# A change to a kernel

A Trainium2 kernel in Tile. Each change is traced through the code before it is run; then its result is given, and at the end why.

## The kernel

This version passes the check below.

~~~python
import math
from contextlib import ExitStack
import concourse.bass as bass
import concourse.tile as tile
from concourse import mybir
from concourse.masks import make_identity
from concourse._compat import with_exitstack
F32 = mybir.dt.float32
AF = mybir.ActivationFunctionType
ALU = mybir.AluOpType
AX = mybir.AxisListType
PSUM = bass.MemoryType.PSUM
P = 128
EPS = 1e-5
@with_exitstack
def tile_perceiver_layer(
    ctx: ExitStack,
    tc: tile.TileContext,
    x: bass.AP,
    context: bass.AP,
    wqT: bass.AP,
    bq: bass.AP,
    wk: bass.AP,
    bk: bass.AP,
    wvT: bass.AP,
    bv: bass.AP,
    woT: bass.AP,
    bo: bass.AP,
    wlT: bass.AP,
    wrT: bass.AP,
    att_l: bass.AP,
    att_r: bass.AP,
    wfT: bass.AP,
    ln_gamma: bass.AP,
    ln_beta: bass.AP,
    router_wT: bass.AP,
    router_b: bass.AP,
    w1: bass.AP,
    b1: bass.AP,
    w2: bass.AP,
    b2: bass.AP,
    out: bass.AP,
):
    nc = tc.nc
    B, T, D = x.shape
    S = context.shape[1]
    NT = B * T
    NTT = NT // P
    ND = D // P
    H = 8
    HD = D // H
    E = b2.shape[0]
    NP1 = w1.shape[1]
    NP2 = w2.shape[1]
    SB = 512
    NSB = -(-S // SB)
    SCALE = 1.0 / math.sqrt(D / 16)
    xf = x.flatten_outer_dims()
    outf = out.flatten_outer_dims()
    const = ctx.enter_context(tc.tile_pool(name="const", bufs=1))
    stream = ctx.enter_context(tc.tile_pool(name="stream", bufs=2))
    small = ctx.enter_context(tc.tile_pool(name="small", bufs=4))
    work = ctx.enter_context(tc.tile_pool(name="work", bufs=2))
    ident = const.tile([P, P], F32, name="ident")
    make_identity(nc, ident)
    eps = const.tile([P, 1], F32, name="eps")
    nc.vector.memset(eps, EPS)
    xs = const.tile([P, NTT, D], F32, name="xs")
    nc.sync.dma_start(out=xs, in_=xf.rearrange("(t p) d -> p t d", p=P))
    def load_cols(src, name):
        t = const.tile([P, src.shape[1]], F32, name=name)
        nc.scalar.dma_start(out=t, in_=src)
        return t
    def load_rows(src, name):
        t = const.tile([P, src.shape[0]], F32, name=name)
        nc.scalar.dma_start(out=t, in_=src.partition_broadcast(P))
        return t
    bq_sb = load_cols(bq, "bq_sb")
    bk_sb = load_cols(bk, "bk_sb")
    bv_sb = load_cols(bv, "bv_sb")
    b1_sb = load_cols(b1, "b1_sb")
    bo_sb = load_rows(bo, "bo_sb")
    gamma_sb = load_rows(ln_gamma, "gamma_sb")
    beta_sb = load_rows(ln_beta, "beta_sb")
    attl_sb = load_rows(att_l, "attl_sb")
    attr_sb = load_rows(att_r, "attr_sb")
    rb_sb = load_rows(router_b, "rb_sb")
    b2_sb = const.tile([E, D], F32, name="b2_sb")
    nc.scalar.dma_start(out=b2_sb, in_=b2)
    rw_sb = const.tile([P, ND, E], F32, name="rw_sb")
    nc.scalar.dma_start(out=rw_sb, in_=router_wT)
    same = const.tile([P, P], F32, name="same")
    nc.gpsimd.memset(same, 0.0)
    for i in range(P // T):
        nc.gpsimd.memset(same[i * T : (i + 1) * T, i * T : (i + 1) * T], 1.0)
    stacked = const.tile([P, T], F32, name="stacked")
    nc.vector.tensor_tensor(stacked, ident[:, 0:T], ident[:, T : 2 * T], ALU.add)
    before = const.tile([P, E, E], F32, name="before")
    nc.gpsimd.memset(before, 0.0)
    for e in range(1, E):
        nc.gpsimd.memset(before[:, e, 0:e], 1.0)
    hT = const.tile([P, ND, NT], F32, name="hT")
    gates = const.tile([P, NTT, E], F32, name="gates")
    def layernorm(dst, src):
        stats = small.tile([P, 6], F32, tag="stats", name="stats")
        mv = small.tile([P, 2], F32, tag="mv", name="mv")
        rstd = small.tile([P, 1], F32, tag="rstd", name="rstd")
        nc.vector.bn_stats(out=stats, in_=src)
        nc.vector.bn_aggr(out=mv, in_=stats)
        nc.scalar.activation(rstd, mv[:, 1:2], AF.Sqrt, bias=eps)
        nc.vector.reciprocal(rstd, rstd)
        nc.vector.tensor_scalar(dst, src, mv[:, 0:1], rstd, ALU.subtract, ALU.mult)
    with ExitStack() as attn:
        wpool = attn.enter_context(tc.tile_pool(name="wpool", bufs=3))
        ps = attn.enter_context(tc.tile_pool(name="ps", bufs=2, space=PSUM))
        def load_weight(src, eng):
            t = wpool.tile([P, ND, D], F32, tag="w", name="w")
            eng.dma_start(out=t, in_=src.rearrange("(k p) e -> p k e", p=P))
            return t
        def transpose_tile(dst, src, t):
            tr = ps.tile([P, ND, P], F32, tag="tr", name="tr")
            for k in range(ND):
                nc.tensor.transpose(tr[:, k, :], src[:, k * P : (k + 1) * P], ident)
            nc.vector.tensor_copy(dst[:, :, t * P : (t + 1) * P], tr)
        def project_T(dst, w, src, bias):
            for m in range(ND):
                mm = ps.tile([P, NT], F32, tag="mm", name="mm", bufs=3)
                for k in range(ND):
                    nc.tensor.matmul(
                        mm,
                        w[:, k, m * P : (m + 1) * P],
                        src[:, k, :],
                        start=(k == 0),
                        stop=(k == ND - 1),
                    )
                if bias is None:
                    nc.vector.tensor_copy(dst[:, m, :], mm)
                else:
                    nc.scalar.activation(
                        dst[:, m, :], mm, AF.Identity, bias=bias[:, m : m + 1]
                    )
        def project(w, src, t):
            mm = ps.tile([P, D], F32, tag="mm", name="mm", bufs=3)
            for k in range(ND):
                nc.tensor.matmul(
                    mm,
                    src[:, k, t * P : (t + 1) * P],
                    w[:, k, :],
                    start=(k == 0),
                    stop=(k == ND - 1),
                )
            return mm
        with ExitStack() as cross:
            cpool = cross.enter_context(tc.tile_pool(name="cpool", bufs=8))
            tpool = cross.enter_context(tc.tile_pool(name="tpool", bufs=2))
            one = cross.enter_context(tc.tile_pool(name="one", bufs=1))
            wq_sb = load_weight(wqT, nc.sync)
            wk_sb = load_weight(wk, nc.sync)
            wv_sb = load_weight(wvT, nc.gpsimd)
            wo_sb = load_weight(woT, nc.gpsimd)
            for t in range(NTT):
                xn = work.tile([P, D], F32, tag="xn", name="xn")
                layernorm(xn, xs[:, t, :])
                transpose_tile(hT, xn, t)
            qT = one.tile([P, ND, NT], F32, tag="qT", name="qT")
            project_T(qT, wq_sb, hT, bq_sb)
            qkT = one.tile([P, ND, NT], F32, tag="qkT", name="qkT")
            project_T(qkT, wk_sb, qT, None)
            qb = one.tile([P, NTT], F32, tag="qb", name="qb")
            qb_ps = ps.tile([P, NTT], F32, tag="sc", name="qb_ps")
            for t in range(NTT):
                for k in range(ND):
                    nc.tensor.matmul(
                        qb_ps[:, t : t + 1],
                        qT[:, k, t * P : (t + 1) * P],
                        bk_sb[:, k : k + 1],
                        start=(k == 0),
                        stop=(k == ND - 1),
                    )
            nc.vector.tensor_scalar(qb, qb_ps, SCALE, None, ALU.mult)
            for t in range(NTT):
                cs = {}
                for j in range(NSB):
                    n = min(SB, S - j * SB)
                    for i in range(2):
                        src = context[2 * t + i, j * SB : j * SB + n, :]
                        if n == SB:
                            c = cpool.tile([P, SB // P, D], F32, tag="c", name="c")
                            nc.sync.dma_start(
                                out=c, in_=src.rearrange("(c p) d -> p c d", p=P)
                            )
                        else:
                            assert n <= P
                            c = cpool.tile([P, 1, D], F32, tag="cl", name="cl", bufs=3)
                            nc.sync.dma_start(out=c[:n, 0, :], in_=src)
                        cs[j, i] = c
                sc = one.tile([P, S], F32, tag="sc", name="sc")
                mx = small.tile([P, NSB], F32, tag="mx", name="mx")
                for j in range(NSB):
                    n = min(SB, S - j * SB)
                    cT = []
                    for i in range(2):
                        ct = tpool.tile([P, ND, SB], F32, tag="cT", name="cT")
                        for k in range(ND):
                            tr = ps.tile([P, SB], F32, tag="tr", name="tr")
                            for c in range(-(-n // P)):
                                w = min(P, n - c * P)
                                nc.tensor.transpose(
                                    tr[:, c * P : c * P + w],
                                    cs[j, i][:w, c, k * P : (k + 1) * P],
                                    ident[:w, :w],
                                )
                            if k % 2:
                                nc.scalar.copy(ct[:, k, :n], tr[:, :n])
                            else:
                                nc.vector.tensor_copy(ct[:, k, :n], tr[:, :n])
                        cT.append(ct)
                    sc_ps = ps.tile([P, SB], F32, tag="sc", name="sc_ps")
                    for k in range(ND):
                        for i in range(2):
                            r = t * P + i * T
                            nc.tensor.matmul(
                                sc_ps[i * T : (i + 1) * T, :n],
                                qkT[:, k, r : r + T],
                                cT[i][:, k, :n],
                                start=(k == 0),
                                stop=(k == ND - 1),
                            )
                    blk = sc[:, j * SB : j * SB + n]
                    nc.scalar.activation(
                        blk, sc_ps[:, :n], AF.Identity, bias=qb[:, t : t + 1], scale=SCALE
                    )
                    nc.vector.tensor_reduce(mx[:, j : j + 1], blk, AX.X, ALU.max)
                nmax = small.tile([P, 1], F32, tag="nmax", name="nmax")
                nc.vector.tensor_reduce(nmax, mx, AX.X, ALU.max, negate=True)
                ssum = small.tile([P, 1], F32, tag="ssum", name="ssum")
                nc.scalar.activation(sc, sc, AF.Exp, bias=nmax, accum_out=ssum)
                rsum = small.tile([P, 1], F32, tag="rsum", name="rsum")
                nc.vector.reciprocal(rsum, ssum)
                av = ps.tile([P, D], F32, tag="mm", name="av", bufs=3)
                for j in range(NSB):
                    n = min(SB, S - j * SB)
                    nch = -(-n // P)
                    tr = ps.tile([P, SB // P, P], F32, tag="tr", name="tr")
                    for c in range(nch):
                        w = min(P, n - c * P)
                        s0 = j * SB + c * P
                        nc.tensor.transpose(tr[:w, c, :], sc[:, s0 : s0 + w], ident)
                    pT = tpool.tile([P, SB // P, P], F32, tag="pT", name="pT")
                    w = min(P, n)
                    nc.vector.tensor_copy(pT[:w, :nch, :], tr[:w, :nch, :])
                    for c in range(nch):
                        for i in range(2):
                            nc.tensor.matmul(
                                av[i * T : (i + 1) * T, :],
                                pT[:w, c, i * T : (i + 1) * T],
                                cs[j, i][:w, c, :],
                                start=(j == 0 and c == 0),
                                stop=(j == NSB - 1 and c == nch - 1),
                            )
                avg = work.tile([P, D], F32, tag="xn", name="avg")
                nc.vector.tensor_scalar(avg, av, rsum, None, ALU.mult)
                transpose_tile(hT, avg, t)
            vT = one.tile([P, ND, NT], F32, tag="qT", name="vT")
            project_T(vT, wv_sb, hT, bv_sb)
            for t in range(NTT):
                mm = project(wo_sb, vT, t)
                nc.gpsimd.tensor_tensor(xs[:, t, :], xs[:, t, :], bo_sb, ALU.add)
                nc.vector.tensor_tensor(xs[:, t, :], mm, xs[:, t, :], ALU.add)
        with ExitStack() as selfa:
            one = selfa.enter_context(tc.tile_pool(name="selfone", bufs=1))
            wide = selfa.enter_context(tc.tile_pool(name="wide", bufs=2))
            probs = [one.tile([P, H, P], F32, tag=f"probs{i}", name=f"probs{i}") for i in range(2)]
            for pr in probs:
                nc.gpsimd.memset(pr, 0.0)
            wl_sb = load_weight(wlT, nc.gpsimd)
            wr_sb = load_weight(wrT, nc.gpsimd)
            wf_sb = load_weight(wfT, nc.gpsimd)
            hs = one.tile([P, NTT, D], F32, tag="hs", name="hs")
            for t in range(NTT):
                layernorm(hs[:, t, :], xs[:, t, :])
                transpose_tile(hT, hs[:, t, :], t)
            def half_score(dst, f, att):
                lk = wide.tile([P, H, HD], F32, tag="lk", name="lk")
                nc.vector.scalar_tensor_tensor(lk, f, 0.01, f, ALU.mult, ALU.max)
                nc.vector.tensor_tensor(
                    lk, lk, att.unsqueeze(1).to_broadcast([P, H, HD]), ALU.mult
                )
                nc.vector.tensor_reduce(dst, lk, AX.X, ALU.add)
            def per_head(a):
                return a.unsqueeze(2).to_broadcast([a.shape[0], H, T])
            for t in range(NTT):
                fl = wide.tile([P, H, HD], F32, tag="fl", name="fl")
                fr = wide.tile([P, H, HD], F32, tag="fr", name="fr")
                nc.scalar.copy(fl.rearrange("p h d -> p (h d)"), project(wl_sb, hT, t))
                nc.scalar.copy(fr.rearrange("p h d -> p (h d)"), project(wr_sb, hT, t))
                sl = small.tile([P, H], F32, tag="sl", name="sl")
                sr = small.tile([P, H], F32, tag="sr", name="sr")
                half_score(sl, fl, attl_sb)
                half_score(sr, fr, attr_sb)
                dg = wide.tile([P, H, T], F32, tag="dg", name="dg")
                nc.vector.tensor_tensor(
                    dg,
                    stacked.unsqueeze(1).to_broadcast([P, H, T]),
                    per_head(sr),
                    ALU.mult,
                )
                srb = ps.tile([P, H, T], F32, tag="sc", name="srb")
                nc.tensor.matmul(srb, same, dg, start=True, stop=True)
                score = wide.tile([P, H, T], F32, tag="score", name="score")
                nc.vector.tensor_tensor(score, srb, per_head(sl), ALU.add)
                mx = small.tile([P, H], F32, tag="mxh", name="mxh")
                nc.vector.tensor_reduce(mx, score, AX.X, ALU.max)
                nc.vector.tensor_tensor(score, score, per_head(mx), ALU.subtract)
                nc.scalar.activation(score, score, AF.Exp)
                ssum = small.tile([P, H], F32, tag="sumh", name="sumh")
                nc.vector.tensor_reduce(ssum, score, AX.X, ALU.add)
                nc.vector.reciprocal(ssum, ssum)
                pr = probs[t % 2]
                for i in range(P // T):
                    r = slice(i * T, (i + 1) * T)
                    nc.vector.tensor_tensor(
                        pr[r, :, i * T : (i + 1) * T],
                        score[r],
                        per_head(ssum[r, :]),
                        ALU.mult,
                    )
                prT = wide.tile([P, H, P], F32, tag="prT", name="prT")
                for g in range(2):
                    tr = ps.tile([P, H // 2, P], F32, tag="tr", name="tr")
                    for c in range(H // 2):
                        nc.tensor.transpose(tr[:, c, :], pr[:, g * (H // 2) + c, :], ident)
                    nc.scalar.copy(prT[:, g * (H // 2) : (g + 1) * (H // 2), :], tr)
                sa_ps = ps.tile([P, ND, P], F32, tag="mm", name="sa_ps", bufs=3)
                for h in range(H):
                    r = (h % 2) * HD
                    nc.tensor.matmul(
                        sa_ps[r : r + HD, h // 2, :],
                        fr[:, h, :],
                        prT[:, h, :],
                        start=True,
                        stop=True,
                    )
                saT = wide.tile([P, ND, P], F32, tag="saT", name="saT")
                nc.scalar.copy(saT, sa_ps)
                y = wide.tile([P, D], F32, tag="y", name="y")
                nc.vector.tensor_tensor(y, project(wf_sb, saT, 0), hs[:, t, :], ALU.add)
                layernorm(y, y)
                nc.gpsimd.tensor_tensor(y, y, gamma_sb, ALU.mult)
                nc.gpsimd.tensor_tensor(y, y, beta_sb, ALU.add)
                nc.vector.tensor_tensor(xs[:, t, :], xs[:, t, :], y, ALU.add)
            for t in range(NTT):
                xn = work.tile([P, D], F32, tag="xn", name="xn")
                layernorm(xn, xs[:, t, :])
                transpose_tile(hT, xn, t)
            lg_ps = ps.tile([P, NTT, E], F32, tag="sc", name="lg_ps")
            for t in range(NTT):
                for k in range(ND):
                    nc.tensor.matmul(
                        lg_ps[:, t, :],
                        hT[:, k, t * P : (t + 1) * P],
                        rw_sb[:, k, :],
                        start=(k == 0),
                        stop=(k == ND - 1),
                    )
            lg = one.tile([P, NTT, E], F32, tag="lg", name="lg")
            nc.vector.tensor_tensor(
                lg, lg_ps, rb_sb.unsqueeze(1).to_broadcast([P, NTT, E]), ALU.add
            )
            rank = one.tile([P, NTT, E], F32, tag="rank", name="rank")
            full = [P, NTT, E, E]
            above = one.tile(full, F32, tag="above", name="above")
            equal = one.tile(full, F32, tag="equal", name="equal")
            other = lg.unsqueeze(2).to_broadcast(full)
            mine = lg.unsqueeze(3).to_broadcast(full)
            nc.vector.tensor_tensor(above, other, mine, ALU.is_gt)
            nc.vector.tensor_tensor(equal, other, mine, ALU.is_equal)
            nc.vector.tensor_tensor(
                equal, equal, before.unsqueeze(1).to_broadcast(full), ALU.mult
            )
            nc.vector.tensor_tensor(above, above, equal, ALU.add)
            nc.vector.tensor_reduce(rank, above, AX.X, ALU.add)
            top = one.tile([P, NTT], F32, tag="top", name="top")
            nc.vector.tensor_reduce(top, lg, AX.X, ALU.max)
            nc.vector.tensor_tensor(
                lg, lg, top.unsqueeze(2).to_broadcast([P, NTT, E]), ALU.subtract
            )
            nc.scalar.activation(lg, lg, AF.Exp)
            nc.vector.scalar_tensor_tensor(lg, rank, 1.5, lg, ALU.is_lt, ALU.mult)
            nc.vector.tensor_reduce(top, lg, AX.X, ALU.add)
            nc.vector.reciprocal(top, top)
            nc.vector.tensor_tensor(
                gates, lg, top.unsqueeze(2).to_broadcast([P, NTT, E]), ALU.mult
            )
            tr = ps.tile([P, NT], F32, tag="tr", name="tr")
            for t in range(NTT):
                nc.tensor.transpose(tr[:E, t * P : (t + 1) * P], gates[:, t, :], ident)
            gatesT = one.tile([E, NT], F32, tag="gatesT", name="gatesT")
            nc.vector.tensor_copy(gatesT, tr[:E, :])
            for t in range(NTT):
                mm = ps.tile([P, D], F32, tag="mm", name="mm", bufs=3)
                nc.tensor.matmul(
                    mm, gatesT[:, t * P : (t + 1) * P], b2_sb, start=True, stop=True
                )
                nc.vector.tensor_tensor(xs[:, t, :], mm, xs[:, t, :], ALU.add)
    with ExitStack() as ffn:
        gpool = ffn.enter_context(tc.tile_pool(name="gpool", bufs=12))
        hps = ffn.enter_context(tc.tile_pool(name="hps", bufs=2, space=PSUM))
        ops = ffn.enter_context(tc.tile_pool(name="ops", bufs=1, space=PSUM))
        PC = w1.shape[4] // (2 * ND * P)
        NC1 = NP1 * PC
        NC2 = NC1 // NP2
        for e in range(E):
            gs = []
            for i in range(NP1):
                w1_sb = stream.tile([P, ND, 2, PC * P], F32, tag="w1", name="w1_sb")
                nc.sync.dma_start(out=w1_sb.rearrange("p a b c -> p (a b c)"), in_=w1[e, i, :, 0, :])
                g = gpool.tile([P, PC, NT], F32, tag="g", name="g")
                for c in range(PC):
                    hp = []
                    for half in range(2):
                        h = hps.tile([P, NT], F32, tag=f"h{half}", name=f"h{half}")
                        for k in range(ND):
                            nc.tensor.matmul(
                                h,
                                w1_sb[:, k, half, c * P : (c + 1) * P],
                                hT[:, k, :],
                                start=(k == 0),
                                stop=(k == ND - 1),
                            )
                        hp.append(h)
                    col = e * 2 * NC1 + i * PC + c
                    nc.scalar.activation(
                        g[:, c, :], hp[0], AF.Silu, bias=b1_sb[:, col : col + 1]
                    )
                    nc.vector.scalar_tensor_tensor(
                        g[:, c, :],
                        hp[1],
                        b1_sb[:, col + NC1 : col + NC1 + 1],
                        g[:, c, :],
                        ALU.add,
                        ALU.mult,
                    )
                gs.append(g)
            os = [ops.tile([P, D], F32, tag=f"o{t}", name=f"o{t}") for t in range(NTT)]
            for i in range(NP2):
                w2_sb = stream.tile([P, NC2, D], F32, tag="w2", name="w2_sb")
                nc.sync.dma_start(out=w2_sb, in_=w2[e, i])
                for c in range(NC2):
                    n = i * NC2 + c
                    for t in range(NTT):
                        nc.tensor.matmul(
                            os[t],
                            gs[n // PC][:, n % PC, t * P : (t + 1) * P],
                            w2_sb[:, c, :],
                            start=(n == 0),
                            stop=(n == NC1 - 1),
                        )
            for t in range(NTT):
                nc.vector.scalar_tensor_tensor(
                    xs[:, t, :],
                    os[t],
                    gates[:, t, e : e + 1],
                    xs[:, t, :],
                    ALU.mult,
                    ALU.add,
                )
                if e == E - 1:
                    nc.sync.dma_start(out=outf[t * P : (t + 1) * P, :], in_=xs[:, t, :])
def _layout(v):
    import numpy as np
    a = {k: np.asarray(x) for k, x in v.items()}
    def cols(b):
        return b.reshape(-1, P).T
    w1, w2 = a["L0_ffn_w1"], a["L0_ffn_w2"]
    E, H2, D = w1.shape
    hid = H2 // 2
    w1p = w1.reshape(E, 2, hid // 256, 256, D // P, P).transpose(0, 2, 5, 4, 1, 3)
    w1p = w1p.reshape(E, hid // 256, P, 1, -1)
    w2p = w2.reshape(E, D, hid // 512, 4, P).transpose(0, 2, 4, 3, 1)
    rw = a["L0_ffn_router_w"].T.reshape(D // P, P, E).transpose(1, 0, 2)
    laid = {
        "x": a["x"],
        "context": a["ctx_1024"],
        "wqT": a["L0_xattn_Wq"].T,
        "bq": cols(a["L0_xattn_bq"]),
        "wk": a["L0_xattn_Wk"],
        "bk": cols(a["L0_xattn_bk"]),
        "wvT": a["L0_xattn_Wv"].T,
        "bv": cols(a["L0_xattn_bv"]),
        "woT": a["L0_xattn_Wo"].T,
        "bo": a["L0_xattn_bo"],
        "wlT": a["L0_attn_Wl"].T,
        "wrT": a["L0_attn_Wr"].T,
        "att_l": a["L0_attn_att_l"].reshape(-1),
        "att_r": a["L0_attn_att_r"].reshape(-1),
        "wfT": a["L0_attn_Wf"].T,
        "ln_gamma": a["L0_attn_ln_gamma"],
        "ln_beta": a["L0_attn_ln_beta"],
        "router_wT": rw,
        "router_b": a["L0_ffn_router_b"],
        "w1": w1p,
        "b1": cols(a["L0_ffn_b1"]),
        "w2": w2p,
        "b2": a["L0_ffn_b2"],
    }
    return {k: np.ascontiguousarray(x) for k, x in laid.items()}
def kernel(**inputs):
    import concourse.bacc as _bacc
    import concourse.tile as _tile
    from concourse import mybir as _mybir
    from concourse.bass_utils import run_bass_kernel_spmd as _run
    nc = _bacc.Bacc("TRN2", target_bir_lowering=False, num_devices=1)
    arrays, args = {}, []
    for name, a in _layout(inputs).items():
        arrays[f"in_{name}_dram"] = a
        args.append(
            nc.dram_tensor(
                f"in_{name}_dram", a.shape, _mybir.dt.from_np(a.dtype), kind="ExternalInput"
            ).ap()
        )
    shape = inputs["x"].shape
    args.append(nc.dram_tensor("out_0_dram", shape, F32, kind="ExternalOutput").ap())
    with _tile.TileContext(nc) as tc:
        tile_perceiver_layer(tc, *args)
    r = _run(nc, [arrays], core_ids=[0])
    return r.results[0]["out_0_dram"]
~~~

## The check

Each version is built for the chip and then run in the instruction-level simulator with its race detector on. The run must end, and the outputs must be finite and agree with the reference within bounds. A version can fail by a data race, a semaphore race, a deadlock, NaN or inf, wrong values, a read of memory that it has not written, or a refusal by the build. The simulator fills memory that was never written with NaN and refuses most reads of bytes that still belong to an earlier tile. Tile gives a tile its slot at its first write; tiles of one tag take their slots in the order in which the code first writes them, while other ready work may be reordered; a deadlock over slots is found when the kernel is built.

## Change 1, to the kernel above

~~~diff
--- before.py
+++ after.py
@@ -58,7 +58,6 @@
     xf = x.flatten_outer_dims()
     outf = out.flatten_outer_dims()
     const = ctx.enter_context(tc.tile_pool(name="const", bufs=1))
-    stream = ctx.enter_context(tc.tile_pool(name="stream", bufs=2))
     small = ctx.enter_context(tc.tile_pool(name="small", bufs=4))
     work = ctx.enter_context(tc.tile_pool(name="work", bufs=2))
     ident = const.tile([P, P], F32, name="ident")
@@ -71,17 +70,14 @@
         t = const.tile([P, src.shape[1]], F32, name=name)
         nc.scalar.dma_start(out=t, in_=src)
         return t
-    def load_rows(src, name):
-        t = const.tile([P, src.shape[0]], F32, name=name)
+    def load_rows(src, name, pool=const):
+        t = pool.tile([P, src.shape[0]], F32, name=name)
         nc.scalar.dma_start(out=t, in_=src.partition_broadcast(P))
         return t
     bq_sb = load_cols(bq, "bq_sb")
     bk_sb = load_cols(bk, "bk_sb")
     bv_sb = load_cols(bv, "bv_sb")
     b1_sb = load_cols(b1, "b1_sb")
-    bo_sb = load_rows(bo, "bo_sb")
-    gamma_sb = load_rows(ln_gamma, "gamma_sb")
-    beta_sb = load_rows(ln_beta, "beta_sb")
     attl_sb = load_rows(att_l, "attl_sb")
     attr_sb = load_rows(att_r, "attr_sb")
     rb_sb = load_rows(router_b, "rb_sb")
@@ -99,8 +95,37 @@
     nc.gpsimd.memset(before, 0.0)
     for e in range(1, E):
         nc.gpsimd.memset(before[:, e, 0:e], 1.0)
-    hT = const.tile([P, ND, NT], F32, name="hT")
-    gates = const.tile([P, NTT, E], F32, name="gates")
+    tri = const.tile([P, P], F32, name="tri")
+    nc.gpsimd.memset(tri, 1.0)
+    nc.gpsimd.affine_select(
+        out=tri, in_=tri, pattern=[[1, P]], compare_op=ALU.is_gt, fill=0.0, base=0,
+        channel_multiplier=-1,
+    )
+    ones = const.tile([P, P], F32, name="ones")
+    nc.gpsimd.memset(ones, 1.0)
+    first = const.tile([P, E], F32, name="first")
+    for e in range(E):
+        nc.gpsimd.memset(first[:, e : e + 1], float(e * NT))
+    masks = const.tile([P, NTT, E], F32, name="masks")
+    place = const.tile([P, NTT, 2], mybir.dt.int32, name="place")
+    weight = const.tile([P, NTT, 2], F32, name="weight")
+    counts = const.tile([1, E], mybir.dt.int32, name="counts")
+    dram = ctx.enter_context(tc.tile_pool(name="dram", bufs=1, space=bass.MemoryType.DRAM))
+    sorted_x = dram.tile([E * NT, D], F32, name="sorted_x")
+    sorted_y = dram.tile([E * NT, D], F32, name="sorted_y")
+    NPAN = NP1 + NP2
+    PAN = w1.shape[4]
+    EARLY, LATE = 3, 13
+    early = ctx.enter_context(tc.tile_pool(name="early", bufs=EARLY))
+    panels = {}
+    def load_panel(n, pool):
+        e, i = divmod(n, NPAN)
+        t = pool.tile([P, PAN], F32, tag="panel", name="panel")
+        src = w1[e, i, :, 0, :] if i < NP1 else w2[e, i - NP1].rearrange("p c d -> p (c d)")
+        nc.sync.dma_start(out=t, in_=src)
+        panels[n] = t
+    for n in range(EARLY):
+        load_panel(n, early)
     def layernorm(dst, src):
         stats = small.tile([P, 6], F32, tag="stats", name="stats")
         mv = small.tile([P, 2], F32, tag="mv", name="mv")
@@ -111,6 +136,20 @@
         nc.vector.reciprocal(rstd, rstd)
         nc.vector.tensor_scalar(dst, src, mv[:, 0:1], rstd, ALU.subtract, ALU.mult)
     with ExitStack() as attn:
+        wide_const = attn.enter_context(tc.tile_pool(name="wide_const", bufs=1))
+        hT = wide_const.tile([P, ND, NT], F32, name="hT")
+        xr = wide_const.tile([P, NTT, D], F32, name="xr")
+        bo_sb = load_rows(bo, "bo_sb", wide_const)
+        gamma_sb = load_rows(ln_gamma, "gamma_sb", wide_const)
+        beta_sb = load_rows(ln_beta, "beta_sb", wide_const)
+        zeros = wide_const.tile([P, D], F32, name="zeros")
+        nc.gpsimd.memset(zeros, 0.0)
+        for e in range(E):
+            for table in (sorted_x, sorted_y):
+                nc.gpsimd.dma_start(
+                    out=table[e * NT : (e + 1) * NT, :].rearrange("(j p) d -> p j d", p=P),
+                    in_=zeros.unsqueeze(1).to_broadcast([P, NTT, D]),
+                )
         wpool = attn.enter_context(tc.tile_pool(name="wpool", bufs=3))
         ps = attn.enter_context(tc.tile_pool(name="ps", bufs=2, space=PSUM))
         def load_weight(src, eng):
@@ -151,7 +190,7 @@
                 )
             return mm
         with ExitStack() as cross:
-            cpool = cross.enter_context(tc.tile_pool(name="cpool", bufs=8))
+            cpool = cross.enter_context(tc.tile_pool(name="cpool", bufs=7))
             tpool = cross.enter_context(tc.tile_pool(name="tpool", bufs=2))
             one = cross.enter_context(tc.tile_pool(name="one", bufs=1))
             wq_sb = load_weight(wqT, nc.sync)
@@ -277,6 +316,7 @@
             wr_sb = load_weight(wrT, nc.gpsimd)
             wf_sb = load_weight(wfT, nc.gpsimd)
             hs = one.tile([P, NTT, D], F32, tag="hs", name="hs")
+            scattered = []
             for t in range(NTT):
                 layernorm(hs[:, t, :], xs[:, t, :])
                 transpose_tile(hT, hs[:, t, :], t)
@@ -349,124 +389,178 @@
                 nc.gpsimd.tensor_tensor(y, y, gamma_sb, ALU.mult)
                 nc.gpsimd.tensor_tensor(y, y, beta_sb, ALU.add)
                 nc.vector.tensor_tensor(xs[:, t, :], xs[:, t, :], y, ALU.add)
-            for t in range(NTT):
-                xn = work.tile([P, D], F32, tag="xn", name="xn")
+                xn = xr[:, t, :]
                 layernorm(xn, xs[:, t, :])
-                transpose_tile(hT, xn, t)
-            lg_ps = ps.tile([P, NTT, E], F32, tag="sc", name="lg_ps")
-            for t in range(NTT):
+                tr = ps.tile([P, ND, P], F32, tag="tr", name="tr")
+                for k in range(ND):
+                    nc.tensor.transpose(tr[:, k, :], xn[:, k * P : (k + 1) * P], ident)
+                rT = wide.tile([P, ND, P], F32, tag="rT", name="rT")
+                nc.vector.tensor_copy(rT, tr)
+                lg_ps = ps.tile([P, E], F32, tag="sc", name="lg_ps")
                 for k in range(ND):
                     nc.tensor.matmul(
-                        lg_ps[:, t, :],
-                        hT[:, k, t * P : (t + 1) * P],
-                        rw_sb[:, k, :],
-                        start=(k == 0),
-                        stop=(k == ND - 1),
-                    )
-            lg = one.tile([P, NTT, E], F32, tag="lg", name="lg")
-            nc.vector.tensor_tensor(
-                lg, lg_ps, rb_sb.unsqueeze(1).to_broadcast([P, NTT, E]), ALU.add
-            )
-            rank = one.tile([P, NTT, E], F32, tag="rank", name="rank")
-            full = [P, NTT, E, E]
-            above = one.tile(full, F32, tag="above", name="above")
-            equal = one.tile(full, F32, tag="equal", name="equal")
-            other = lg.unsqueeze(2).to_broadcast(full)
-            mine = lg.unsqueeze(3).to_broadcast(full)
-            nc.vector.tensor_tensor(above, other, mine, ALU.is_gt)
-            nc.vector.tensor_tensor(equal, other, mine, ALU.is_equal)
-            nc.vector.tensor_tensor(
-                equal, equal, before.unsqueeze(1).to_broadcast(full), ALU.mult
-            )
-            nc.vector.tensor_tensor(above, above, equal, ALU.add)
-            nc.vector.tensor_reduce(rank, above, AX.X, ALU.add)
-            top = one.tile([P, NTT], F32, tag="top", name="top")
-            nc.vector.tensor_reduce(top, lg, AX.X, ALU.max)
-            nc.vector.tensor_tensor(
-                lg, lg, top.unsqueeze(2).to_broadcast([P, NTT, E]), ALU.subtract
-            )
-            nc.scalar.activation(lg, lg, AF.Exp)
-            nc.vector.scalar_tensor_tensor(lg, rank, 1.5, lg, ALU.is_lt, ALU.mult)
-            nc.vector.tensor_reduce(top, lg, AX.X, ALU.add)
-            nc.vector.reciprocal(top, top)
-            nc.vector.tensor_tensor(
-                gates, lg, top.unsqueeze(2).to_broadcast([P, NTT, E]), ALU.mult
-            )
-            tr = ps.tile([P, NT], F32, tag="tr", name="tr")
+                        lg_ps, rT[:, k, :], rw_sb[:, k, :], start=(k == 0), stop=(k == ND - 1)
+                    )
+                lg = small.tile([P, E], F32, tag="lg", name="lg")
+                nc.vector.tensor_tensor(lg, lg_ps, rb_sb, ALU.add)
+                full = [P, E, E]
+                above = small.tile(full, F32, tag="above", name="above")
+                equal = small.tile(full, F32, tag="equal", name="equal")
+                other = lg.unsqueeze(1).to_broadcast(full)
+                mine = lg.unsqueeze(2).to_broadcast(full)
+                nc.vector.tensor_tensor(above, other, mine, ALU.is_gt)
+                nc.vector.tensor_tensor(equal, other, mine, ALU.is_equal)
+                nc.vector.tensor_tensor(equal, equal, before, ALU.mult)
+                nc.vector.tensor_tensor(above, above, equal, ALU.add)
+                rank = small.tile([P, E], F32, tag="rank", name="rank")
+                nc.vector.tensor_reduce(rank, above, AX.X, ALU.add)
+                nc.vector.tensor_scalar(masks[:, t, :], rank, 1.5, None, ALU.is_lt)
+                pos = ps.tile([P, E], F32, tag="sc", name="pos")
+                for u in range(t + 1):
+                    nc.tensor.matmul(
+                        pos, tri if u == t else ones, masks[:, u, :], start=(u == 0), stop=(u == t)
+                    )
+                picks = small.tile([P, 2, E], F32, tag="picks", name="picks")
+                nc.vector.tensor_scalar(picks[:, 0, :], rank, 0.5, None, ALU.is_lt)
+                nc.vector.tensor_scalar(picks[:, 1, :], rank, 1.0, None, ALU.is_equal)
+                top = small.tile([P, 1], F32, tag="top", name="top")
+                nc.vector.tensor_reduce(top, lg, AX.X, ALU.max, negate=True)
+                told = small.tile([P, 2, E], F32, tag="told", name="told")
+                nc.scalar.activation(told[:, 1, :], lg, AF.Exp, bias=top)
+                nc.vector.tensor_tensor(told[:, 1, :], told[:, 1, :], masks[:, t, :], ALU.mult)
+                norm = small.tile([P, 1], F32, tag="norm", name="norm")
+                nc.vector.tensor_reduce(norm, told[:, 1, :], AX.X, ALU.add)
+                nc.vector.reciprocal(norm, norm)
+                nc.vector.tensor_scalar(told[:, 1, :], told[:, 1, :], norm, None, ALU.mult)
+                nc.vector.tensor_tensor(told[:, 0, :], pos, first, ALU.add)
+                both = small.tile([P, 2, 2, E], F32, tag="both", name="both")
+                nc.vector.tensor_tensor(
+                    both,
+                    picks.unsqueeze(2).to_broadcast([P, 2, 2, E]),
+                    told.unsqueeze(1).to_broadcast([P, 2, 2, E]),
+                    ALU.mult,
+                )
+                found = small.tile([P, 2, 2], F32, tag="found", name="found")
+                nc.vector.tensor_reduce(found, both, AX.X, ALU.add)
+                nc.vector.tensor_copy(place[:, t, :], found[:, :, 0])
+                nc.vector.tensor_copy(weight[:, t, :], found[:, :, 1])
+                for c in range(2):
+                    scattered.append(
+                        nc.gpsimd.indirect_dma_start(
+                            out=sorted_x,
+                            out_offset=bass.IndirectOffsetOnAxis(ap=place[:, t, c : c + 1], axis=0),
+                            in_=xn,
+                            in_offset=None,
+                        )
+                    )
+                tg = ps.tile([E, P], F32, tag="tr", name="tg")
+                nc.tensor.transpose(tg, told[:, 1, :], ident)
+                gT = small.tile([E, P], F32, tag="gT", name="gT")
+                nc.scalar.copy(gT, tg)
+                mm = ps.tile([P, D], F32, tag="mm", name="mm", bufs=3)
+                nc.tensor.matmul(mm, gT, b2_sb, start=True, stop=True)
+                nc.vector.tensor_tensor(xs[:, t, :], mm, xs[:, t, :], ALU.add)
+            cnt = ps.tile([1, E], F32, tag="sc", name="cnt")
             for t in range(NTT):
-                nc.tensor.transpose(tr[:E, t * P : (t + 1) * P], gates[:, t, :], ident)
-            gatesT = one.tile([E, NT], F32, tag="gatesT", name="gatesT")
-            nc.vector.tensor_copy(gatesT, tr[:E, :])
-            for t in range(NTT):
-                mm = ps.tile([P, D], F32, tag="mm", name="mm", bufs=3)
                 nc.tensor.matmul(
-                    mm, gatesT[:, t * P : (t + 1) * P], b2_sb, start=True, stop=True
-                )
-                nc.vector.tensor_tensor(xs[:, t, :], mm, xs[:, t, :], ALU.add)
+                    cnt, ones[:, 0:1], masks[:, t, :], start=(t == 0), stop=(t == NTT - 1)
+                )
+            nc.vector.tensor_copy(counts, cnt)
     with ExitStack() as ffn:
-        gpool = ffn.enter_context(tc.tile_pool(name="gpool", bufs=12))
-        hps = ffn.enter_context(tc.tile_pool(name="hps", bufs=2, space=PSUM))
-        ops = ffn.enter_context(tc.tile_pool(name="ops", bufs=1, space=PSUM))
-        PC = w1.shape[4] // (2 * ND * P)
+        late = ffn.enter_context(tc.tile_pool(name="late", bufs=LATE))
+        rows = ffn.enter_context(tc.tile_pool(name="rows", bufs=2))
+        cols = ffn.enter_context(tc.tile_pool(name="cols", bufs=2))
+        gpool = ffn.enter_context(tc.tile_pool(name="gpool", bufs=2))
+        tps = ffn.enter_context(tc.tile_pool(name="tps", bufs=2, space=PSUM))
+        hps = ffn.enter_context(tc.tile_pool(name="hps", bufs=3, space=PSUM))
+        ops = ffn.enter_context(tc.tile_pool(name="ops", bufs=2, space=PSUM))
+        PC = PAN // (2 * ND * P)
         NC1 = NP1 * PC
         NC2 = NC1 // NP2
+        NB = NT // P
+        engines = [mybir.EngineType.PE, mybir.EngineType.Activation, mybir.EngineType.DVE, mybir.EngineType.SP]
+        def load_rows_of(e):
+            r = rows.tile([P, NB, D], F32, tag="r", name="r")
+            nc.scalar.dma_start(
+                out=r, in_=sorted_x[e * NT : (e + 1) * NT, :].rearrange("(j p) d -> p j d", p=P)
+            )
+            return r
+        def turn(r, j):
+            tr = tps.tile([P, ND, P], F32, tag="t", name="t")
+            for k in range(ND):
+                nc.tensor.transpose(tr[:, k, :], r[:, j, k * P : (k + 1) * P], ident)
+            xT = cols.tile([P, ND, P], F32, tag="xT" if j else "x0", name="xT", bufs=3 if j else 2)
+            nc.vector.tensor_copy(xT, tr)
+            return xT
+        def block(e, j, xT, r):
+            g = gpool.tile([P, NC1, P], F32, tag="g", name="g")
+            for n in range(NC1):
+                w = panels[e * NPAN + n // PC].rearrange(
+                    "p (k h c) -> p k h c", k=ND, h=2
+                )
+                h = hps.tile([P, 2, P], F32, tag="h", name="h")
+                for half in range(2):
+                    for k in range(ND):
+                        nc.tensor.matmul(
+                            h[:, half, :],
+                            w[:, k, half, (n % PC) * P : (n % PC + 1) * P],
+                            xT[:, k, :],
+                            start=(k == 0),
+                            stop=(k == ND - 1),
+                        )
+                col = e * 2 * NC1 + n
+                nc.scalar.activation(
+                    g[:, n, :], h[:, 0, :], AF.Silu, bias=b1_sb[:, col : col + 1]
+                )
+                nc.vector.scalar_tensor_tensor(
+                    g[:, n, :],
+                    h[:, 1, :],
+                    b1_sb[:, col + NC1 : col + NC1 + 1],
+                    g[:, n, :],
+                    ALU.add,
+                    ALU.mult,
+                )
+            ahead = turn(r, j + 1) if j + 1 < NB else None
+            o = ops.tile([P, D], F32, tag="o", name="o")
+            for n in range(NC1):
+                w = panels[e * NPAN + NP1 + n // NC2].rearrange("p (c d) -> p c d", c=NC2)
+                nc.tensor.matmul(
+                    o, g[:, n, :], w[:, n % NC2, :], start=(n == 0), stop=(n == NC1 - 1)
+                )
+            y = work.tile([P, D], F32, tag="y", name="y")
+            nc.scalar.copy(y, o)
+            nc.scalar.dma_start(out=sorted_y[e * NT + j * P : e * NT + (j + 1) * P, :], in_=y)
+            if j + 1 < NB:
+                with tc.If(held[e] > (j + 1) * P):
+                    block(e, j + 1, ahead, r)
+        held = [
+            nc.values_load(counts[0:1, e : e + 1], engines=engines, min_val=0, max_val=NT)
+            for e in range(E)
+        ]
+        asked = EARLY
+        r = load_rows_of(0)
+        xT = turn(r, 0)
         for e in range(E):
-            gs = []
-            for i in range(NP1):
-                w1_sb = stream.tile([P, ND, 2, PC * P], F32, tag="w1", name="w1_sb")
-                nc.sync.dma_start(out=w1_sb.rearrange("p a b c -> p (a b c)"), in_=w1[e, i, :, 0, :])
-                g = gpool.tile([P, PC, NT], F32, tag="g", name="g")
-                for c in range(PC):
-                    hp = []
-                    for half in range(2):
-                        h = hps.tile([P, NT], F32, tag=f"h{half}", name=f"h{half}")
-                        for k in range(ND):
-                            nc.tensor.matmul(
-                                h,
-                                w1_sb[:, k, half, c * P : (c + 1) * P],
-                                hT[:, k, :],
-                                start=(k == 0),
-                                stop=(k == ND - 1),
-                            )
-                        hp.append(h)
-                    col = e * 2 * NC1 + i * PC + c
-                    nc.scalar.activation(
-                        g[:, c, :], hp[0], AF.Silu, bias=b1_sb[:, col : col + 1]
-                    )
-                    nc.vector.scalar_tensor_tensor(
-                        g[:, c, :],
-                        hp[1],
-                        b1_sb[:, col + NC1 : col + NC1 + 1],
-                        g[:, c, :],
-                        ALU.add,
-                        ALU.mult,
-                    )
-                gs.append(g)
-            os = [ops.tile([P, D], F32, tag=f"o{t}", name=f"o{t}") for t in range(NTT)]
-            for i in range(NP2):
-                w2_sb = stream.tile([P, NC2, D], F32, tag="w2", name="w2_sb")
-                nc.sync.dma_start(out=w2_sb, in_=w2[e, i])
-                for c in range(NC2):
-                    n = i * NC2 + c
-                    for t in range(NTT):
-                        nc.tensor.matmul(
-                            os[t],
-                            gs[n // PC][:, n % PC, t * P : (t + 1) * P],
-                            w2_sb[:, c, :],
-                            start=(n == 0),
-                            stop=(n == NC1 - 1),
-                        )
-            for t in range(NTT):
+            while asked < min(E * NPAN, e * NPAN + EARLY + LATE):
+                load_panel(asked, early if asked % (EARLY + LATE) < EARLY else late)
+                asked += 1
+            r_next = load_rows_of(e + 1) if e + 1 < E else None
+            xT_next = turn(r_next, 0) if e + 1 < E else None
+            block(e, 0, xT, r)
+            r, xT = r_next, xT_next
+        for t in range(NTT):
+            for c in range(2):
+                y = rows.tile([P, D], F32, tag="back", name="back", bufs=4)
+                nc.gpsimd.indirect_dma_start(
+                    out=y,
+                    out_offset=None,
+                    in_=sorted_y,
+                    in_offset=bass.IndirectOffsetOnAxis(ap=place[:, t, c : c + 1], axis=0),
+                )
                 nc.vector.scalar_tensor_tensor(
-                    xs[:, t, :],
-                    os[t],
-                    gates[:, t, e : e + 1],
-                    xs[:, t, :],
-                    ALU.mult,
-                    ALU.add,
-                )
-                if e == E - 1:
-                    nc.sync.dma_start(out=outf[t * P : (t + 1) * P, :], in_=xs[:, t, :])
+                    xs[:, t, :], y, weight[:, t, c : c + 1], xs[:, t, :], ALU.mult, ALU.add
+                )
+            nc.sync.dma_start(out=outf[t * P : (t + 1) * P, :], in_=xs[:, t, :])
 def _layout(v):
     import numpy as np
     a = {k: np.asarray(x) for k, x in v.items()}
~~~

### Trace

1. The hunks, in order.
- The `stream` pool goes. `load_rows` takes a pool, and `bo_sb`, `gamma_sb`, `beta_sb` move to `wide_const`.
- New constants: `tri`, `ones`, `first`, `masks`, `place`, `weight`, `counts`. New DRAM tiles: `sorted_x`, `sorted_y`. Pool `early` has 3 panels, loaded at once.
- `wide_const` holds `hT`, `xr`, the three rows and `zeros`. DMAs on gpsimd zero both tables.
- `cpool` goes from 8 to 7 slots.
- Routing moves into the self-attention loop: ranks, positions, two scatters per tile, the b2 term, then `counts`.
- The FFN runs on sorted rows, in blocks of 128 under nested `tc.If`. Two gathers per tile then finish `xs`.

2. Shapes. `mm` is [P, D] fp32 in one bank and heads sit at `(h % 2) * HD`, so D = 512, ND = 4, HD = 64, T = 64. `hps` tiles of [P, NT] give NT at most 512; take NTT = 4. `_layout` makes a w1 panel 4·2·256 = 2048 floats and a w2 panel 4·512 = 2048, so both fit PAN and PC = 2. E, hid and S are not printed. The old `gpool` of 12 suggests NP1 = 8, NP2 = 4, and E = 8 is assumed for sums.

3. Does `cpool` with 7 slots hold one t's context? Every `cs[j, i]` lives until the `av` matmuls, so a t needs twice the number of full blocks. Two full blocks need 4 and three need 6; both fit in 7. Four would need 8, and the eighth could never get a slot. S is set by inputs that are not printed. The key is `ctx_1024`, and a length of 1024 plus a tail, or up to 2047, is safe. This is a residual risk, not a finding.

4. Cross-phase space in bytes, with E = 8 and NC1 = 16. `const`: 14880. `early`: 24576. `small`: 4·1792 = 7168. `work`: 8192. `wide_const`: 24576. `wpool`: 24576. `cpool`: 57344 + 6144. `tpool`: 20480. `one`: 16416 + 4S. The sum is 204352 + 4S, against 208 KiB = 212992 as the Trainium skill's SBUF page gives it. S up to about 2100 fits, while an eighth context slot would not, which explains the 7.

5. FFN-phase space. The base is 14880 + 24576 + 7168 + 8192 = 54816. `late`: 13·8192 = 106496. `rows`: 16384 + 8192. `cols`: 4096 + 6144. `gpool`: 2·8192. The total is 212512, which is about 300 below about 212,800. It fits on the assumed sizes, narrowly. PSUM: `tps` 2 + `hps` 3 + `ops` 2 = 7 banks; in attention tr 2 + mm 3 + sc 2 = 7.

6. Is the position right? `affine_select` keeps 1.0 where `-p + i > 0`. `pos[i, e]` is the sum over p of `tri[p, i]·masks[p, e]`, the count of earlier rows only. For t = 0 there is one matmul with start and stop true. For t = 2, u = 0 and 1 use `ones` and u = 2 uses `tri`, one closed group. `first` adds e·NT. Two tokens in one expert never share a place, so scatter indices are unique within each DMA, as the DMA page requires.

7. Are picks and weights right? `other` varies on the last axis and `mine` on the middle one; `before[:, e, 0:e]` breaks ties toward lower e, so ranks 0 and 1 occur once each. `told[:, 1, :]` is exp(lg - max) times the mask over its sum; `top` is negated, so the bias sign is right. `both` is [P, 2, 2, E]; reducing X gives `found[:, c, 0]` as place and `found[:, c, 1]` as weight. Places stay below 4096, exact in fp32 and int32.

8. Are engine and memory rules kept? GpSimd touches only SBUF in the memsets, select and adds. `told[:, 0, :]` has one PSUM input. `tg` is [E, P] from [P, E] with `ident`, valid. `gT` is copied before the b2 matmul. `cnt` is [1, E] from `ones[:, 0:1]`, and `counts` is written before `values_load`.

9. Who owns the scatter source? `xn = xr[:, t, :]` is written once per t, and the later b2 addition changes `xs`, not `xr`. `wide_const` can close only after its readers, since Tile tracks the DMA reads. `hT` is no longer overwritten by the router, and its last readers are the `project` calls.

10. Could `load_rows_of` run before the scatters? `scattered` is appended and never used, which raises the question. Both the zeroing DMA and the scatter name `sorted_x` as output, and the scatter is given the whole table. The read slices that same tile. Tile's access history then orders zero fill, scatter, read, with semaphores. The unused list takes no wait away.

11. Are unwritten rows read? Rows past an expert's count hold zeros, so `turn(r, j + 1)` reads finite values even when the next block is skipped. With a count of 130, blocks 0 and 1 run: the outer block is unconditional and 130 > 128 admits the next. 256 is not passed. Gather places reach offset 129 at most, inside block 1. A count of 128 needs only block 0. The nesting is sound because thresholds grow.

12. Panel slots. e = 0 asks 3..15, all `late`, since `asked % 16 >= 3`. e = 1 asks 16..27: 16, 17, 18 go to `early` over 0, 1, 2, and 19..27 to `late` over 3..11. Those readers are all in expert 0, traced earlier. e = 2 asks 28..39, replacing 12..23 of expert 1. The last expert stops at E·NPAN. Expert e needs up to 12e + 11 and has up to 12e + 15. No cycle forms.

13. Other FFN rings. `r` and `r_next` take 2 slots, `x0` has 2, and `xT` sees at most three turns per expert with 3 slots. `g`, `h`, `o` are consumed within a block. Panel loads and row loads stand outside any `tc.If`. The registers for `held` are loaded on PE, Activation, DVE and SP, covering every engine that a block uses. Pool has no instruction inside.

14. The end. Each gather waits on all writes of `sorted_y`, conditional ones included, by tile tracking. `xs` already holds the residual and b2 term, and the two additions add weight times row. That equals the old sum over gates, as unpicked experts had weight zero.

15. No fault is forced by the printed lines. The riskiest new access is the read of `sorted_x` after indirect scatters, closed by both naming the same tracked DRAM tile. Remaining doubts are the roughly 300-byte margin on assumed sizes, the unprinted S against 7 slots, and conditional completion handled by the builder. The forecast is a pass.

Verdict before the run: it passes the check (chance of passing: 76 in 100).

### Result

The version passed the check.

## Why change 1 passed

A near version deadlocked:

~~~text
DeadlockException: Deadlock detected!
Tile xT_2999 (needed by I-2816, BassTileConditionalBlock from kernel.py::526) is waiting for a slot of tag 'xT' (without tag= or offset=, a tile's tag is its name) of pool 'cols' (bufs=2); all of that tag's slots are held by xT_2589, xT_2794.
If the tiles on a line above must be live at the same time, raise bufs= for their tag or give some of them another tag.
  line 610, in kernel: with _tile.TileContext(nc) as tc:
~~~

From that version to this one:

~~~diff
--- before.py
+++ after.py
@@ -143,4 +143,12 @@
         gamma_sb = load_rows(ln_gamma, "gamma_sb", wide_const)
         beta_sb = load_rows(ln_beta, "beta_sb", wide_const)
+        zeros = wide_const.tile([P, D], F32, name="zeros")
+        nc.gpsimd.memset(zeros, 0.0)
+        for e in range(E):
+            for table in (sorted_x, sorted_y):
+                nc.gpsimd.dma_start(
+                    out=table[e * NT : (e + 1) * NT, :].rearrange("(j p) d -> p j d", p=P),
+                    in_=zeros.unsqueeze(1).to_broadcast([P, NTT, D]),
+                )
         wpool = attn.enter_context(tc.tile_pool(name="wpool", bufs=3))
         ps = attn.enter_context(tc.tile_pool(name="ps", bufs=2, space=PSUM))
@@ -471,5 +479,5 @@
         NC2 = NC1 // NP2
         NB = NT // P
-        engines = [mybir.EngineType.PE, mybir.EngineType.Activation, mybir.EngineType.DVE]
+        engines = [mybir.EngineType.PE, mybir.EngineType.Activation, mybir.EngineType.DVE, mybir.EngineType.SP]
         def load_rows_of(e):
             r = rows.tile([P, NB, D], F32, tag="r", name="r")
@@ -482,5 +490,5 @@
             for k in range(ND):
                 nc.tensor.transpose(tr[:, k, :], r[:, j, k * P : (k + 1) * P], ident)
-            xT = cols.tile([P, ND, P], F32, tag="x0" if j == 0 else "xT", name="xT")
+            xT = cols.tile([P, ND, P], F32, tag="xT" if j else "x0", name="xT", bufs=3 if j else 2)
             nc.vector.tensor_copy(xT, tr)
             return xT
~~~

The tightest place is tag `xT` of pool `cols`. With NB = 4 (NT = 512, inferred from shapes), `block` makes `ahead` by `turn(r, j + 1)` for j + 1 = 1, 2, 3. Each tile is written before `with tc.If(held[e] > (j + 1) * P)` and read inside that block, which for j + 1 = 1 and 2 also contains the next turn and the next `tc.If`. A Tile `If` is scheduled as one discrete unit. The outer tile is therefore still held while the nested block asks for its own, and the three are held together at the innermost level.

The near version gave this tag the pool default of two slots. The message shows exactly that: `xT_2999`, needed by conditional block I-2816, waits while `xT_2589` and `xT_2794` hold both. They are likely the turns for j = 3, 1 and 2. The line `bufs=3 if j else 2` adds the third slot, and `x0` keeps two for `xT` and `xT_next`.

The deciding rule is that a tag needs at least as many slots as it has tiles live together across nested conditional blocks. The unit rule comes from Tile's description, and the holding of both slots from the message. The third slot also fits: the pools open in the FFN phase, the 54816 bytes of `const`, `early`, `small` and `work` included, come to 212512 bytes per partition against about 212,800, if E = 8 and NC1 = 16. The near version's failure was found while building, so nothing reached a chip.

The trace in hindsight. The forecast was right. Step 13 decided it, with "`xT` sees at most three turns per expert with 3 slots". It counted turns but did not say that nesting keeps all three held, and step 15 named the `sorted_x` read as the riskiest access instead.

Step 3 is false in "or up to 2047, is safe": `assert n <= P` limits the tail to 128, so three full blocks reach only 1536 + 128 = 1664.

Steps 2, 4 and 5 rest on guessed E and NP1; recounting on those values gives the same 204352 + 4S and 212512.

The pass settles for these inputs the doubts over the space margin, S against 7 slots, and completion of the conditional blocks in the build and simulator. Behaviour on the chip is not run.

To carry over. Where a kernel prefetches a tile before a `tc.If` and reads it inside, with the same pattern nested in that block, count one slot of the tag per nesting level, since outer tiles stay held while inner ones are allocated.
